# A change to a kernel

A Trainium2 kernel in raw Bass. Each change is traced through the code before it is run; then its result is given, and at the end why.

## The inputs

The reference program's inputs, by name, type and shape:

~~~text
x: float32 [128, 64, 128]
ctx_1024: float32 [128, 64, 128]
mask_1x1xSxS2_if1: int32 [1, 1, 64, 64]
mask_BxS2_if1: int32 [128, 64]
g_xattn: float32 [4]
g_ffn: float32 [4]
L0_xattn_Wq: float32 [128, 128]
L0_xattn_Wk: float32 [128, 128]
L0_xattn_Wv: float32 [128, 128]
L0_xattn_Wp: float32 [128, 128]
L0_xattn_bp: float32 [128]
L0_ffn_ln_gamma: float32 [128]
L0_ffn_ln_beta: float32 [128]
L0_ffn_router_w: float32 [8, 128]
L0_ffn_gate_up_w: float32 [8, 768, 128]
L0_ffn_down_w: float32 [8, 128, 384]
L0_ffn_shared_gate_up_w: float32 [256, 128]
L0_ffn_shared_down_w: float32 [128, 128]
L1_xattn_Wq: float32 [128, 128]
L1_xattn_bq: float32 [128]
L1_xattn_Wk: float32 [128, 128]
L1_xattn_bk: float32 [128]
L1_xattn_Wv: float32 [128, 128]
L1_xattn_bv: float32 [128]
L1_xattn_Wo: float32 [128, 128]
L1_xattn_bo: float32 [128]
L1_ffn_gate_w: float32 [8, 128]
L1_ffn_gate_b: float32 [8]
L1_ffn_rms_w: float32 [8]
L1_ffn_w1: float32 [8, 128, 256]
L1_ffn_b1: float32 [8, 256]
L1_ffn_w2: float32 [8, 256, 128]
L1_ffn_b2: float32 [8, 128]
L2_xattn_w_q: float32 [128, 128]
L2_xattn_w_k: float32 [128, 128]
L2_xattn_w_v: float32 [128, 128]
L2_xattn_w_o: float32 [128, 128]
L2_ffn_weight: float32 [128, 128]
L2_ffn_bias: float32 [128]
L3_xattn_Wq: float32 [16, 128, 8]
L3_xattn_bq: float32 [16, 8]
L3_xattn_Wk: float32 [16, 128, 8]
L3_xattn_bk: float32 [16, 8]
L3_xattn_Wv: float32 [16, 128, 8]
L3_xattn_bv: float32 [16, 8]
L3_xattn_Wo: float32 [128, 128]
L3_xattn_bo: float32 [128]
L3_ffn_router_w: float32 [8, 128]
L3_ffn_w1: float32 [8, 512, 128]
L3_ffn_b1: float32 [8, 512]
L3_ffn_w2: float32 [8, 128, 512]
L3_ffn_b2: float32 [8, 128]
~~~

## The kernel

This version passes the check below. Parts that the changes do not touch are left out, as marked.

~~~python
from contextlib import ExitStack
import numpy as np
import concourse.bass as bass
from concourse import mybir
F32 = mybir.dt.float32
F16 = mybir.dt.float16
BF16 = mybir.dt.bfloat16
F8 = mybir.dt.float8e4
I32 = mybir.dt.int32
ALU = mybir.AluOpType
ACT = mybir.ActivationFunctionType
AX = mybir.AxisListType.X
P = 128
BATCH, SEQ, D = 128, 64, 128
H, DH = 16, 8
# ... lines 16 to 18 left out
CW = LT * P
CHUNKS = TILES // LT
# ... lines 21 to 51 left out
def program(nc, a, out):
    xg = nc.dram_tensor("xg", (XROWS, XW), F32, kind="Internal").ap()
    yg = nc.dram_tensor("yg", (YROWS, D), F32, kind="Internal").ap()
    rawd = nc.dram_tensor("rawd", (2, 2, P, CW), F32, kind="Internal").ap()
    with ExitStack() as ctx:
# ... lines 57 to 91 left out
        vsum = sb("vsum", [P, 2, CW])
# ... lines 93 to 183 left out
        raw_ok, raw_ld = map(sem, ("raw_ok", "raw_ld"))
        raw_st = [sem("raw_st0"), sem("raw_st1")]
# ... lines 186 to 214 left out
        def val(i, u, per, plus):
            return per * u + plus if i is None else i * (2 * per) + (per * u + plus)
# ... lines 217 to 219 left out
        def xs(i, u, t, n=1):
            if i is None:
                return x_sb[:, (u * LT + t) * D:(u * LT + t + n) * D]
            return x_sb[:, bass.ds(i * (2 * CW) + (u * LT + t) * D, n * D)]
        def ctx_count(lay, i, u):
            n = 16 * (lay * (10 - u % 2) + u // 2 + 1)
            return n if i is None else i * 16 + n
        def v_ready(e, lay, i, u):
            if lay == 0:
                e.wait_ge(v_ok, val(i, u, 1, 1))
            else:
                e.wait_ge(q_ev, val(i, u, QUSES[lay], qbase(lay) + 2))
        def qbase(lay):
            return NP * sum(QUSES[:lay]) + (lay + 1 if lay else 0)
        def ahead(u, s, by):
            return u + (s + by) // LT, (s + by) % LT
        def v3(ap, n):
            return ap.rearrange("p (a b) -> p a b", a=n)
        block = ctx.enter_context(nc.Block())
        @block.sync
        def _(sp):
            nconst = [0]
            def load(dst, src, s=const_in, **kw):
                sp.dma_start(dst, src, **kw).then_inc(s, 16)
                nconst[0] += s is const_in
            x_tiles = x_sb[:, 0:TILES * D].rearrange("p (t d) -> p t d", d=D)
            x_dram = a["x"].rearrange("(t p) d -> p t d", p=P)
            load(x_tiles[:, 0:LT, :], x_dram[:, 0:LT, :], x_in)
            for dst, name in ((ident, "ident"), (cosk, "cosk"), (sink, "sink"), (cosv, "cosv"), (sinv, "sinv"),
                              (vec, "vec"), (b1, "b1")):
                load(dst[:, :], a[name])
            load(rows[:, :, :], a["rows"])
            load(b2[:, :], a["b2"])
            load(rw[:, :, :], a["rw"])
            load(rbc[:, :, :], a["rbc"].broadcast_to([P, 4, E]))
            load(bias2[:, :], a["L2_bias"].broadcast_to([P, D]))
            load(wqs[:, 0, :], a["L2_w"])
            load(tri[:, :], a["tri"])
            load(tcon[:, :], a["tcon"].broadcast_to([P, 32 + NB + E * E]))
            load(tokc[:, :], a["tokc"])
            load(tg[:, :], a["gates"].broadcast_to([P, 8]))
            for b in range(2):
                load(m_int[b * SEQ:(b + 1) * SEQ, 0, 0, :], a["mask_qk"])
            assert nconst[0] == N_CONST
            sp.wait_ge(init, N_INIT)
            def attention(lay):
                load(w_att[:, 0:6 if lay == 0 else 4, :], a[f"watt{lay}"], watt_in)
                def load_ffn():
                    load(wsh if lay == 0 else w_ffn[:, 0:a["wffn1"].shape[1]], a[f"wffn{lay}"], wffn_in, max_dma_last_dim=8192)
                def ctx_load(i, u):
                    if i is None:
                        src = a["ctxT"][:, u * CW:(u + 1) * CW]
                        if u >= 2:
                            v_ready(sp, lay, i, u - 2)
                    else:
                        src = a["ctxT"][:, bass.ds(sp.snap(i * (2 * CW) + u * CW), CW)]
                        v_ready(sp, lay, i, u - 2)
                    sp.dma_start(ctxT[:, u % 2, :], src).then_inc(ctx_in[u % 2], 16)
                def spread_k(i, u):
                    b = u % 2
                    if lay == 0:
                        sp.wait_ge(kt_ok, val(i, u, 1, 1))
                    else:
# ... lines 283 to 288 stand in the diff
                    for b in range(2):
                        src = a["mask_bk"][:, b, at, :]
                        sp.dma_start(m_int[:, b, :, :], src.broadcast_to([P, LT, SEQ])).then_inc(mask_in, 16)
                def y_load(i, u):
                    m = MO[0]
                    if i is None:
                        src = yg[u * 2 * CW:(u + 1) * 2 * CW, :]
                        if u >= 2:
                            sp.wait_ge(m["c_ok"], u - 1)
                    else:
                        src = yg[bass.ds(sp.snap(i * (4 * CW) + u * 2 * CW), 2 * CW), :]
                        sp.wait_ge(m["c_ok"], val(i, u, 1, -1))
                    sp.dma_start(yin[u % 2], src.rearrange("(t p c) d -> p t c d", p=P, c=2)).then_inc(m[f"yi{u % 2}"], 16)
                if lay == 1:
                    y_load(None, 0)
                    y_load(None, 1)
                ctx_load(None, 0)
                ctx_load(None, 1)
                if lay == 0:
                    load(x_tiles[:, LT:, :], x_dram[:, LT:, :], x_rest)
                spread_k(None, 0)
                if lay == 2:
                    masks(None, 0)
                    masks(None, 1)
                ctx_load(None, 2)
                spread_k(None, 1)
# ... lines 315 to 320 stand in the diff
                    if lay == 2:
                        masks(i, u + 2)
                    spread_k(i, u + 2)
                if lay == 1:
                    y_load(None, 2)
                turn(None, 0)
                turn(None, 1)
                with sp.Fori(0, (CHUNKS - 6) // 2) as i:
                    turn(i, 2)
# ... lines 330 to 335 stand in the diff
                sp.wait_ge(ctx_in[0], 160 * (lay + 1))
                sp.wait_ge(ctx_in[1], 144 * (lay + 1))
            def experts(lay):
                m = MO[lay]
                sp.wait_ge(m["tab"], 1)
                for x in range(E):
                    row = sp.value_load(padrow[0:1, x:x + 1], min_val=0, max_val=XROWS - SLOT)
                    sp.dma_start(xg[bass.ds(row, SLOT), :], a["pads"][x * SLOT:(x + 1) * SLOT, :]).then_inc(pad_done, 16)
                sp.wait_ge(pad_done, 16 * E * (1 + lay // 3))
                for k in range(4):
                    sp.wait_ge(m[f"sd{k}"], 16 * 2 * GT * (NG // 4))
                def rows_in(j):
                    b = j % RBUF
                    if j >= RBUF:
                        sp.wait_ge(m["t_ps"], j - RBUF + 1)
                        sp.wait_ge(m["row"], 4 * (j - RBUF + 1))
                    row = sp.value_load(table[0:1, j, 0:1], min_val=0, max_val=XROWS - SLOT)
                    sp.dma_start(xin[:, b, :, :], xg[bass.ds(row, SLOT), :].rearrange("(t p) d -> p t d", p=P))                        .then_inc(m[f"xl{b}"], 16)
                for j in range(NB):
                    rows_in(j)
            def results_in():
                m = MO[3]
                for u in range(CHUNKS):
                    if u >= 4:
                        sp.wait_ge(m["c_ok"], u - 3)
                    sp.dma_start(yfin[u % 4], yg[u * 2 * CW:(u + 1) * 2 * CW, :].rearrange("(t p c) d -> p t c d", p=P, c=2))\
                        .then_inc(m[f"yi{u % 4}"], 16)
            attention(0)
            barrier(sp, 0)
            barrier(sp, 1)
            experts(0)
            barrier(sp, 2)
            attention(1)
            barrier(sp, 3)
            barrier(sp, 4)
            attention(2)
            barrier(sp, 5)
            attention(3)
            barrier(sp, 6)
            experts(3)
            barrier(sp, 7)
            results_in()
        @block.gpsimd
        def _(pool):
            e = pool
            for s in CREDITED:
                e.sem_inc(s, K0)
            n_init = [0]
            def fill(ap, v):
                e.memset(ap, v).then_inc(init, 1)
                n_init[0] += 1
            fill(x_sb[:, TILES * D:], 0.0)
            fill(mhalf[:, :], -0.5)
            fill(ones[:, :], 1.0)
# ... lines 390 to 436 left out
            def y_sum(i, u):
                m = MO[0]
                e.wait_ge(m[f"yi{u % 2}"], 16 * (u // 2 + 1) if i is None else i * 16 + 16 * (u // 2 + 1))
                e.tensor_tensor(yin[u % 2][:, :, 0, :], yin[u % 2][:, :, 0, :], yin[u % 2][:, :, 1, :], ALU.add)\
                    .then_inc(m["y2"], 1)
            def attention(lay):
# ... lines 443 to 454 left out
                def turn(i, u):
# ... lines 456 to 459 left out
                    if i is not None or u + 2 <= CHUNKS:
# ... lines 461 to 605 left out
        def _(act):
# ... lines 607 to 611 left out
            def xt(ph, i, u):
                n = val(i, u, 1, ph * NP + 1)
                e.wait_ge(xt_ps, n)
                if i is not None or u >= 2:
# ... lines 616 to 626 left out
            def k_out(lay, i, u):
                n0 = lay * NK
                if i is not None or u + n0 > 0:
                    e.wait_ge(kexp_in, val(i, u, 16 * H, 16 * H * n0))
                if i is not None or u >= 2:
                    e.wait_ge(s_ps, val(i, u - 1, LT, K0 + lay * NS))
                kw = {} if lay in (0, 2) else {"bias": vec[:, (1 if lay == 1 else 4):(2 if lay == 1 else 5)]}
                q_use(lay, i, u, 0, kT[:, :], **kw)
                if lay == 0:
                    if i is not None or u > 0:
                        e.wait_ge(v_ok, val(i, u, 1, 0))
                    q_use(lay, i, u, 1, kv_rot[:, :])
            def v_out(lay, i, u):
                if lay == 0:
                    if i is not None or u > 0:
                        e.wait_ge(v_ok, val(i, u, 1, 0))
                    q_use(lay, i, u, 2, v32[:, :])
                    e.wait_ge(kt_ok, val(i, u, 1, 1))
                    q_use(lay, i, u, 3, kv_rot[:, :])
                    return
                e.wait_ge(q_ps, val(i, u, 3, qbase(lay) + 2))
                if i is not None or u >= 2:
                    e.wait_ge(pv_ps, val(i, u - 1, LT, K0 + lay * TILES))
                for par in range(2):
                    rows_ = slice(64 * par, 64 * par + 64)
                    ins = e.activation(v2[rows_, u % 2, :, :].rearrange("p t (x y) -> p (t x) y", y=32)[:, :, DH * par:DH * par + DH],
                                       v3(psY[rows_, :], 64), ACT.Copy)
                ins.then_inc(q_ev, 1)
            def v_place(u):
                e.wait_ge(rope1, 5 * u + 5)
                if u >= 2:
                    e.wait_ge(pv_ps, val(None, u - 1, LT, K0))
                for par in range(2):
                    rows_ = slice(64 * par, 64 * par + 64)
                    m = e.activation(v2[rows_, u % 2, :, :].rearrange("p t (x y) -> p (t x) y", y=32)[:, :, DH * par:DH * par + DH],
                                     v3(v32[rows_, :], 64), ACT.Copy)
                m.then_inc(v_ok, 1)
            def q_out(lay, i, u):
                if i is not None or u >= 2:
                    e.wait_ge(s_ps, val(i, u - 1, LT, K0 + lay * NS))
                kw = {} if lay in (0, 2) else {"bias": vec[:, (8 if lay == 1 else 9):(9 if lay == 1 else 10)]}
                q_use(lay, i, u, QUSES[lay] - 1, qT[:, u % 2, :], scale=ATTN_SCALE, **kw)
            def exps(lay, i, u, s):
                e.wait_ge(s_sub, val(i, u, LT, K0 + lay * NS + s + 1))
                e.activation(sc[:, s % 2], sc[:, s % 2], ACT.Exp).then_inc(p_ok, 1)
            def p_high(lay, i, u, s):
                e.wait_ge(t_ps, val(i, u, LT, K0 + lay * NT + s + 1))
                e.wait_ge(pv_ps, val(i, u, LT, K0 + lay * TILES + s - 1))
                e.activation(pT[:, s % 2, :], psT[:, :], ACT.Copy).then_inc(pt_ok, 1)
            def heads_out(lay, i, u, h):
                e.wait_ge(pv_ps, val(i, u, LT, K0 + lay * TILES + 2 * h + 2))
                if h == 0 and (i is not None or u > 0 or lay > 0):
                    n = 16 * (lay * (CHUNKS // 2) + (u + 1) // 2)
                    e.wait_ge(raw_st[(u + 1) % 2], n if i is None else i * 16 + n)
                e.activation(raw[:, :, 2 * P * h:2 * P * h + 2 * P], psO[:, :].rearrange("p (a n) -> p a n", a=2), ACT.Copy)\
                    .then_inc(raw_ok, 1)
                if h == 1:
# ... lines 684 to 696 stand in the diff
                e.activation(rden[:, :], vsum[:, 1, :], ACT.Ln).then_inc(ln_d, 1)
                e.wait_ge(ln_d, val(i, u, 1, lay * CHUNKS + 1))
                e.activation(rden[:, :], rden[:, :], ACT.Exp, scale=-1.0).then_inc(rd_ok, 1)
            def bias_out(lay):
                if lay == 2:
                    return
                if lay != 0:
                    e.activation(kv_rot[:, 0:P], ident[:, :], ACT.Identity, bias=vec[:, (2 if lay == 1 else 5):(3 if lay == 1 else 6)],
                                 scale=0.0).then_inc(bv_ok, 1)
                e.wait_ge(gb_ps, lay - lay // 3 + 1)
                e.activation(gbo[:, :], psX[:, 0:D], ACT.Copy, scale=tg[:, lay:lay + 1]).then_inc(gb_ok, 1)
            def attention(lay):
                e.preload_act_table_set("natural_log_exp_and_others")
                bias_out(lay)
                k_out(lay, None, 0)
                v_out(lay, None, 0)
                xt(ATT[lay], None, 0)
                q_out(lay, None, 0)
                k_out(lay, None, 1)
                xt(ATT[lay], None, 1)
                exps(lay, None, 0, 0)
                exps(lay, None, 0, 1)
                p_high(lay, None, 0, 0)
                def turn(i, u):
                    for s in range(LT):
                        if s == 1:
                            q_out(lay, i, u + 1)
                        if s == 3 and (i is not None or u + 2 <= CHUNKS):
                            xt(ATT[lay], i, u + 2)
                        if s == 2 and (i is not None or u > 0):
                            inverse(lay, i, u - 1)
                        p_high(lay, i, *ahead(u, s, 1))
# ... lines 729 to 737 stand in the diff
                turn(None, 0)
                turn(None, 1)
                with e.Fori(0, (CHUNKS - 4) // 2) as i:
                    turn(i, 2)
# ... lines 742 to 748 stand in the diff
                    e.wait_ge(FQ["q8"], val(i, u, 1, -2))
                    if u >= 4:
                        e.wait_ge(FQ["y_ps"], val(i, u, 1, -3))
                    e.sem_inc(s_go, 1)
                    e.activation(xq16[:, :], xq8[:, :], ACT.Copy).then_inc(FQ["q16"], 1)
                def y_out(i, u):
                    e.wait_ge(FQ["y_ps"], val(i, u, 1, -2))
                    if u >= 4:
                        e.wait_ge(FQ["x"], val(i, u, 1, -3))
                    e.activation(y16[:, :], psQ[:, :], ACT.Copy).then_inc(FQ["y16"], 1)
                e.preload_act_table_set("natural_log_exp_and_others")
                k_out(lay, None, 0)
                v_out(lay, None, 0)
                xt(ATT[lay], None, 0)
                q_out(lay, None, 0)
                k_out(lay, None, 1)
                xt(ATT[lay], None, 1)
                exps(lay, None, 0, 0)
                exps(lay, None, 0, 1)
                p_high(lay, None, 0, 0)
                def turn(i, u):
                    inside = u < CHUNKS
                    quantised = 3 <= u < CHUNKS + 3
                    for s in range(LT):
                        if s == 1 and inside:
                            q_out(lay, i, u + 1)
                        if s == 3 and u + 2 <= CHUNKS:
                            xt(ATT[lay], i, u + 2)
                        if s == 2 and 0 < u <= CHUNKS:
                            inverse(lay, i, u - 1)
                        if inside:
                            p_high(lay, i, *ahead(u, s, 1))
# ... lines 781 to 789 stand in the diff
                        if s % 2 == 1 and inside:
                            heads_out(lay, i, u, s // 2)
                    if quantised:
                        y_out(i, u)
                for u in range(4):
                    turn(None, u)
                with e.Fori(0, (CHUNKS - 6) // 2) as i:
                    turn(i, 4)
                    turn(i, 5)
                for u in range(CHUNKS - 2, CHUNKS + 3):
                    turn(None, u)
            def attention_routed(lay):
                m = MO[lay]
                def turned(c):
                    e.wait_ge(m["xt_ps"], c + 1)
                    if c >= 1:
                        e.wait_ge(m["r_ps"], c)
                    if lay == 0:
                        e.activation(xTd[lay][:, :], psX[:, :], ACT.Identity, bias=vec[:, 7:8], scale=vec[:, 6:7])\
                            .then_inc(m["xt_sb"], 1)
                    else:
                        e.activation(xTd[lay][:, :], psX[:, :], ACT.Copy).then_inc(m["xt_sb"], 1)
                def logits_out(c):
                    e.wait_ge(m["r_ps"], c + 1)
                    if c >= 2:
                        e.wait_ge(m["seq"], MSTEPS[lay] * (c // 2 - 1) + 2)
                    b = c % 2 * LT * E
                    e.activation(lgt[:, b:b + LT * E], psX[:, 0:LT * E], ACT.Copy).then_inc(m["lg"], 1)
                def expo(g):
                    e.wait_ge(m["seq"], MSTEPS[lay] * g + 2)
                    e.activation(mlg[:, 1, :], mlg[:, 0, :], ACT.Exp).then_inc(m["exp"], 1)
                def expo2(g):
                    e.wait_ge(m["seq"], MSTEPS[lay] * g + 13)
                    e.activation(mcol[:, 6, :], mcol[:, 5, :], ACT.Exp).then_inc(m["exp"], 1)
                def rank_out(g):
                    e.wait_ge(m["rank_ps"], g + 1)
                    if g >= 1:
                        e.wait_ge(m["seq"], MSTEPS[lay] * (g - 1) + 21)
                    e.activation(rnk[:, :], psX[:, GT * E:2 * GT * E], ACT.Copy).then_inc(m["rk"], 1)
                e.preload_act_table_set("natural_log_exp_and_others")
                bias_out(lay)
                k_out(lay, None, 0)
                v_out(lay, None, 0)
                xt(ATT[lay], None, 0)
                q_out(lay, None, 0)
                if lay == 0:
                    v_place(0)
                k_out(lay, None, 1)
                xt(ATT[lay], None, 1)
                exps(lay, None, 0, 0)
                exps(lay, None, 0, 1)
                p_high(lay, None, 0, 0)
                for u in range(CHUNKS + 4):
                    inside = u < CHUNKS
                    c = u - 3
                    for s in range(LT):
                        if s == 0 and u >= 5 and u % 2 == 1:
                            expo((u - 5) // 2)
                        if s == 1 and inside:
                            q_out(lay, None, u + 1)
                        if s == 3 and u >= 5 and u % 2 == 1:
                            rank_out((u - 5) // 2)
                            if lay == 0:
                                expo2((u - 5) // 2)
                        if s == 3 and u + 2 <= CHUNKS:
                            xt(ATT[lay], None, u + 2)
                        if s == 2 and 0 < u <= CHUNKS:
                            inverse(lay, None, u - 1)
                        if inside:
                            p_high(lay, None, *ahead(u, s, 1))
# ... lines 860 to 875 stand in the diff
                f = FF[1]
                e.wait_ge(f["r_seq"], val(i, u, RSTEPS[1], REXP[1][0]))
                e.activation(rt[:, 4, :], rt[:, 3, :], ACT.Exp, scale=2.0 * float(np.sqrt(E))).then_inc(f["r_exp"], 1)
            def feed_forward(lay):
                if lay == 2:
                    return
                ph = FFP[lay]
                f, nb = FF[lay], sum(GROUPS[lay])
                def block_act(i, u, hb):
                    n = u * nb + hb
                    e.wait_ge(f["up_ps"], val(i, u, nb, K0 + hb + 1))
                    e.wait_ge(f["dn_ps"], val(i, u, nb, K0 + hb - 3))
                    e.activation(hbuf[:, n % 4, :], psU[n % 4], ACT.Gelu, bias=b1[:, hb:hb + 1]).then_inc(f["act_ok"], 1)
                e.wait_ge(b2_ps, 1)
                e.activation(gbo[:, :], psY[:, 0:D], ACT.Copy).then_inc(b2_ok, 1)
                xt(ph, None, 0)
                route_exp(None, 0)
                with e.Fori(0, CHUNKS // 2) as i:
                    for u in range(2):
                        for hb in range(nb):
                            block_act(i, u, hb)
                            if hb == 4:
                                xt(ph, i, u + 1)
                            if hb == 10:
                                route_exp(i, u + 1)
            def shared_expert():
                def xt_in(c):
                    e.wait_ge(sh_t, CHUNKS + c + 1)
                    if c >= 2:
                        e.wait_ge(su_ps, c - 1)
                    e.activation(xT[:, c % 2, :], psX[:, :], ACT.Identity, bias=vec[:, 7:8], scale=vec[:, 6:7]).then_inc(sh_xt, 1)
                def silu(c):
                    e.wait_ge(su_ps, c + 1)
                    if c >= 2:
                        e.wait_ge(su_h, c - 1)
                    e.activation(sg[:, c % 2, :], psU[2 * (c % 2)], ACT.Silu).then_inc(su_act, 1)
                xt_in(0)
                xt_in(1)
                for c in range(CHUNKS):
                    silu(c)
                    if c + 2 < CHUNKS:
                        xt_in(c + 2)
            def experts(lay):
                m, n = MO[lay], HB[lay]
                def turned(j):
                    e.wait_ge(m["t_ps"], j + 1)
                    if j >= 2:
                        e.wait_ge(m["up_ps"], (j - 1) if lay == 0 else 2 * (j - 1))
                    if lay == 0:
                        e.activation(xgT[:, j % 2, :], psX[:, 0:SLOT], ACT.Identity, bias=vec[:, 7:8], scale=vec[:, 6:7])\
                            .then_inc(m["t_sb"], 1)
                    else:
                        e.activation(xgT[:, j % 2, :], psX[:, 0:SLOT], ACT.Copy).then_inc(m["t_sb"], 1)
# ... lines 929 to 990 left out
        def _(pe):
# ... lines 992 to 994 left out
            def ln_t(ph, i, u):
                n = val(i, u, 1, ph * NP + 1)
                e.wait_ge(ln_xn, n)
                if ph in ATT and (i is not None or u >= 4):
                    e.wait_ge(x_up, val(i, u - 4, 1, K0 + ATT.index(ph) * CHUNKS + 1))
                if ph in ATT and i is None and u in (1, 2, 3):
                    e.wait_ge(xt_sb, ph * NP + u)
                if ph not in ATT and (i is not None or u > 0):
# ... lines 1003 to 1006 left out
            def q_free(lay, i, u, j):
                n0 = qbase(lay) + j
                if i is not None or QUSES[lay] * u + n0 > 0:
# ... lines 1010 to 1058 left out
            def weigh(lay, i, u, s):
                b = u % 2
                if s == 0:
                    v_ready(e, lay, i, u)
                if s % 2 == 0 and (i is not None or lay + u + s > 0):
                    e.wait_ge(raw_ok, val(i, u, 2, lay * 2 * CHUNKS + s // 2))
                e.wait_ge(pt_ok, val(i, u, LT, lay * NT + s + 1 + K0))
                for half in range(2):
                    for hi in range(2):
                        for c in range(4):
                            at = (c + 4 * hi) * P + 64 * half
                            to = hi * 2 * P + s % 2 * P + 64 * half
                            m = e.matmul(psO[32 * c:32 * c + 32, to:to + 64],
                                         v2[:, b, 2 * s + half, 64 * c + 32 * hi:64 * c + 32 * hi + 32],
                                         pT[:, s % 2, at:at + 64], start=True, stop=True)
                m.then_inc(pv_ps, 1)
            def bias_row(lay):
                if lay == 2:
                    return
                if lay != 0:
                    e.wait_ge(bv_ok, lay - lay // 3)
                    e.matmul(psX[:, 0:D], kv_rot[:, 0:P], w_att[:, 3, :], start=True, stop=False)
                e.matmul(psX[:, 0:D], ones[0:1, :], rows[0:1, lay, :], start=(lay == 0), stop=True).then_inc(gb_ps, 1)
                e.wait_ge(gb_ok, lay - lay // 3 + 1)
            def out_proj(lay, i, u):
                e.wait_ge(at_sb, val(i, u, 1, lay * CHUNKS + 1 + K0))
                if i is not None or u + 3 <= CHUNKS:
                    e.wait_ge(xt_sb, val(i, u + 3, 1, ATT[lay] * NP + 1))
                elif u >= 1:
                    e.wait_ge(x_up, val(i, u, 1, lay * CHUNKS + K0))
                for t in range(LT):
                    m = e.matmul(psX[:, t * D:(t + 1) * D], aT[:, t * P:(t + 1) * P], w_att[:, 3, :], start=True, stop=True)
                m.then_inc(y_ps, 1)
            def attention(lay):
                e.wait_ge(watt_in, 16 * (lay + 1))
                bias_row(lay)
                k_proj(lay, None, 0)
                v_proj(lay, None, 0)
                ln_t(ATT[lay], None, 0)
                q_proj(lay, None, 0)
                k_proj(lay, None, 1)
                ln_t(ATT[lay], None, 1)
                scores(lay, None, 0, 0)
                scores(lay, None, 0, 1)
                p_turn(lay, None, 0, 0)
                def turn(i, u):
                    for s in range(LT):
                        scores(lay, i, *ahead(u, s, 2))
                        if s == 1:
                            q_proj(lay, i, u + 1)
                        if s == 3 and (i is not None or u + 2 <= CHUNKS):
                            ln_t(ATT[lay], i, u + 2)
                        p_turn(lay, i, *ahead(u, s, 1))
# ... lines 1112 to 1118 stand in the diff
                turn(None, 0)
                turn(None, 1)
                with e.Fori(0, (CHUNKS - 4) // 2) as i:
                    turn(i, 2)
                    turn(i, 3)
                turn(None, CHUNKS - 2)
                turn(None, CHUNKS - 1)
                out_proj(lay, None, CHUNKS - 1)
            def attention_quantised(lay):
                def turn_x(i, u):
                    e.wait_ge(FQ["xn"], val(i, u, 1, -2))
                    e.wait_ge(x_up, val(i, min(u, CHUNKS + 1), 1, K0 + lay * CHUNKS - 1))
                    for t in range(LT):
                        m = e.transpose(psX[:, t * P:(t + 1) * P], xnq[:, t, :], ident[:, :])
                    m.then_inc(FQ["t_ps"], 1)
                def linear(i, u):
                    if u >= CHUNKS:
                        e.wait_ge(FQ["y16"], u - 3)
                    e.wait_ge(FQ["q16"], val(i, u, 1, -2))
                    e.wait_ge(q_ev, val(i, min(u + 2, CHUNKS + 1), QUSES[lay], qbase(lay) + 1))
                    for t in range(LT):
                        m = e.matmul(psQ[:, t * D:(t + 1) * D], xq16[:, t * P:(t + 1) * P], wq16[:, :], start=True, stop=True)
                    m.then_inc(FQ["y_ps"], 1)
                e.wait_ge(wq_ok, 8)
                e.wait_ge(watt_in, 16 * (lay + 1))
                k_proj(lay, None, 0)
                v_proj(lay, None, 0)
                ln_t(ATT[lay], None, 0)
                q_proj(lay, None, 0)
                k_proj(lay, None, 1)
                ln_t(ATT[lay], None, 1)
                scores(lay, None, 0, 0)
                scores(lay, None, 0, 1)
                p_turn(lay, None, 0, 0)
                def turn(i, u):
                    inside = u < CHUNKS
                    quantised = 3 <= u < CHUNKS + 3
                    for s in range(LT):
                        if inside:
                            scores(lay, i, *ahead(u, s, 2))
                        if s == 1 and inside and u >= 4:
                            e.wait_ge(FQ["y16"], val(i, u, 1, -3))
                        if s == 1 and inside:
                            q_proj(lay, i, u + 1)
                        if s == 1 and quantised:
                            turn_x(i, u)
                        if s == 3 and quantised:
                            e.wait_ge(FQ["q8"], val(i, u, 1, -2))
                        if s == 3 and u + 2 <= CHUNKS:
                            ln_t(ATT[lay], i, u + 2)
                        if inside:
                            p_turn(lay, i, *ahead(u, s, 1))
# ... lines 1171 to 1177 stand in the diff
                        if s == 3 and 0 < u <= CHUNKS:
                            out_proj(lay, i, u - 1)
                for u in range(4):
                    turn(None, u)
                with e.Fori(0, (CHUNKS - 6) // 2) as i:
                    turn(i, 4)
                    turn(i, 5)
                for u in range(CHUNKS - 2, CHUNKS + 3):
                    turn(None, u)
            def attention_routed(lay):
                m = MO[lay]
                def turn_x(c):
                    e.wait_ge(m["xn"], c + 1)
                    e.wait_ge(x_up, K0 + lay * CHUNKS + c + 2 if c + 2 <= CHUNKS else K0 + (lay + 1) * CHUNKS)
                    for t in range(LT):
                        mm = e.transpose(psX[:, t * P:(t + 1) * P], ring[c // 2 % 4][:, c % 2 * LT + t, 0:D], ident[:, :])
                    mm.then_inc(m["xt_ps"], 1)
                def route(c):
                    e.wait_ge(m["xt_sb"], c + 1)
                    for t in range(LT):
                        mm = e.matmul(psX[:, t * E:(t + 1) * E], xTd[lay][:, t * P:(t + 1) * P], rw[:, 0 if lay == 0 else 2, :],
                                      start=True, stop=True)
                    mm.then_inc(m["r_ps"], 1)
                def rank(g):
                    e.wait_ge(m["seq"], MSTEPS[lay] * g + 18)
                    out8 = psX[:, GT * E:2 * GT * E].rearrange("p (t x) -> p t x", t=GT)
                    e.matmul(out8, tri16[:, :], mask16[:, :, :], start=True, stop=False)
                    for t in range(GT - 1):
                        e.matmul(out8[:, t + 1:, :], ones16[:, :], mask16[:, t:t + 1, :].broadcast_to([P, GT - 1 - t, E]),
                                 start=False, stop=False, skip_group_check=True)
                    e.matmul(out8, ones16[:, :], macc[:, lay // 3, g % 2, :].rearrange("p (a x) -> p a x", a=1)
                             .broadcast_to([P, GT, E]), start=False, stop=True).then_inc(m["rank_ps"], 1)
                e.wait_ge(watt_in, 16 * (lay + 1))
                bias_row(lay)
                k_proj(lay, None, 0)
                v_proj(lay, None, 0)
                ln_t(ATT[lay], None, 0)
                q_proj(lay, None, 0)
                k_proj(lay, None, 1)
                ln_t(ATT[lay], None, 1)
                scores(lay, None, 0, 0)
                scores(lay, None, 0, 1)
                p_turn(lay, None, 0, 0)
                for u in range(CHUNKS + 4):
                    inside = u < CHUNKS
                    c = u - 3
                    for s in range(LT):
                        if inside:
                            scores(lay, None, *ahead(u, s, 2))
                        if s == 1 and inside:
                            q_proj(lay, None, u + 1)
                        if s == 1 and 0 <= c < CHUNKS:
                            turn_x(c)
                        if s == 2 and 0 <= c < CHUNKS:
                            route(c)
                        if s == 3 and 0 <= c < CHUNKS:
                            e.wait_ge(m["lg"], c + 1)
                        if s == 3 and u >= 5 and u % 2 == 1:
                            rank((u - 5) // 2)
                        if inside:
                            p_turn(lay, None, *ahead(u, s, 1))
                        if s == 3 and u >= 5 and u % 2 == 1:
                            e.wait_ge(m["rk"], (u - 5) // 2 + 1)
                        if s == 3 and u + 2 <= CHUNKS:
                            ln_t(ATT[lay], None, u + 2)
                        if inside:
# ... lines 1244 to 1250 stand in the diff
                e.wait_ge(m["seq"], MSTEPS[lay] * (NG - 1) + 20)
                e.matmul(psO[:, 0:E], ones16[:, :], macc[:, lay // 3, NG % 2, :], start=True, stop=True).then_inc(m["cnt_ps"], 1)
            def router(i, u):
                f = FF[1]
                e.wait_ge(xt_sb, val(i, u, 1, FFP[1] * NP + 1))
                if i is not None or u > 0:
                    e.wait_ge(f["r_seq"], val(i, u - 1, RSTEPS[1], REXP[1][0]))
                for t in range(LT):
                    m = e.matmul(psQ[:, t * E:(t + 1) * E], xT[:, u % 2, t * P:(t + 1) * P], rw[:, 1, :],
                                 start=True, stop=True)
                m.then_inc(f["r_ps"], 1)
            def shared_expert():
                def turn_in(c):
                    e.wait_ge(sh_n, CHUNKS + c + 1)
                    if c >= 1:
                        e.wait_ge(sh_xt, CHUNKS + c)
                    for t in range(LT):
                        m = e.transpose(psX[:, t * P:(t + 1) * P], xnb[c % 2][:, t, :], ident[:, :])
                    m.then_inc(sh_t, 1)
                def up(c):
                    e.wait_ge(sh_xt, CHUNKS + c + 1)
                    if c >= 2:
                        e.wait_ge(su_h, c - 1)
                    x = xT[:, c % 2, :]
                    e.matmul(psU[2 * (c % 2)], wsh[:, 0:P], x, start=True, stop=True)
                    e.matmul(psU[2 * (c % 2) + 1], wsh[:, P:2 * P], x, start=True, stop=True).then_inc(su_ps, 1)
                def down(c):
                    e.wait_ge(su_h, c + 1)
                    if c >= 2:
                        e.wait_ge(su_x, c - 1)
                    for t in range(LT):
                        m = e.matmul(psG[c % 2][:, t * D:(t + 1) * D], hbuf[:, c % 2, t * P:(t + 1) * P], wsh[:, 2 * P:3 * P],
                                     start=True, stop=True)
                    m.then_inc(sd_ps, 1)
                turn_in(0)
                turn_in(1)
                up(0)
                for c in range(CHUNKS):
                    if c + 2 < CHUNKS:
                        turn_in(c + 2)
                    if c + 1 < CHUNKS:
                        up(c + 1)
                    down(c)
            def experts(lay):
                m, n = MO[lay], HB[lay]
                def turn_x(j):
                    b = j % RBUF
                    e.wait_ge(m[f"xl{b}"], 16 * (j // RBUF + 1))
                    if j >= 1:
                        e.wait_ge(m["t_sb"], j)
                    for t in range(2):
                        mm = e.transpose(psX[:, t * P:(t + 1) * P], xin[:, b, t, 0:D], ident[:, :])
                    mm.then_inc(m["t_ps"], 1)
# ... lines 1304 to 1402 left out
        def _(dve):
# ... lines 1404 to 1438 left out
            def ln_apply(ph, i, u):
# ... lines 1440 to 1442 left out
                if i is not None or ph * NP + u > 0:
# ... lines 1444 to 1449 left out
            def shift(lay, i, u, s):
# ... lines 1451 to 1453 left out
                src = v3(psS[:, :], H)
                e.tensor_reduce(mx[:, :], src, AX, ALU.max).then_inc(s_max, 1)
                e.wait_ge(s_max, n)
                e.tensor_tensor(sc[:, s % 2], src, over_keys(mx[:, :]), ALU.subtract).then_inc(s_sub, 1)
            def normalise(lay, i, u):
                e.wait_ge(y_ps, val(i, u, 1, K0 + lay * CHUNKS))
                e.wait_ge(raw_ld, val(i, u, 32, 32 * (lay * CHUNKS + 1)))
                e.wait_ge(rd_ok, val(i, u, 1, lay * CHUNKS + 1))
                e.tensor_tensor(aT[:, :], vsum[:, 0, :], rden[:, :], ALU.mult).then_inc(at_sb, 1)
# ... lines 1463 to 1481 left out
            def attention(lay):
# ... lines 1483 to 1494 left out
                def turn(i, u):
                    more = i is not None or u + 2 <= CHUNKS
                    for s in range(LT):
# ... lines 1498 to 1500 left out
                        if s == 0:
                            if lay == 1 and u + 2 < CHUNKS:
                                combine(i, u + 2)
                            if i is not None or u >= 2:
# ... lines 1505 to 1511 left out
                        if s == 2 and (i is not None or u > 0):
# ... lines 1513 to 1523 left out
            def attention_quantised(lay):
# ... lines 1525 to 1561 left out
                def turn(i, u):
                    inside = u < CHUNKS
                    for s in range(LT):
                        if inside:
                            shift(lay, i, *ahead(u, s, 2))
                        if s == 0:
                            if 2 <= u < CHUNKS + 2:
                                x_update(lay, i, u - 2)
                            if inside:
# ... lines 1571 to 1593 left out
            def attention_routed(lay):
# ... lines 1595 to 1700 left out
                for u in range(CHUNKS + 5):
# ... lines 1702 to 1704 left out
                    inside = u < CHUNKS
                    for s in range(LT):
                        if inside:
# ... lines 1708 to 2015 left out
~~~

## The check

Each version is built for the chip and then run in the instruction-level simulator with its race detector on. The run must end, and the outputs must be finite and agree with the reference within bounds. A version can fail by a data race, a semaphore race, a deadlock, NaN or inf, wrong values, a read of memory that it has not written, or a refusal by the build. The simulator fills memory that was never written with NaN and refuses most reads of bytes that still belong to an earlier tile.

## Change 1, to the kernel above

~~~diff
--- before.py
+++ after.py
@@ -283,6 +283,13 @@
                         sp.wait_ge(q_ev, val(i, u, QUSES[lay], qbase(lay) + 1))
                     for h in range(H):
                         sp.dma_start(kexp[DH * h:DH * h + DH, b, h % PAIRS, :], kT[DH * h:DH * h + DH, :]).then_inc(kexp_in, 16)
+                def heads_in(i, u):
+                    b = u % 2
+                    e_ = 16 * (lay * (CHUNKS // 2) + u // 2 + 1)
+                    sp.wait_ge(raw_st[b], e_ if i is None else i * 16 + e_)
+                    src = rawd[b].rearrange("h (c v j) n -> (h c) v j n", c=4, v=2)
+                    for v in (1, 0):
+                        sp.dma_start(vsum[:, v, :], src[:, v, :, :]).then_inc(raw_ld, 16)
                 def masks(i, u):
                     at = slice(u * LT, u * LT + LT) if i is None else bass.ds(sp.snap(i * (2 * LT) + u * LT), LT)
                     sp.wait_ge(m_ok, val(i, u, 1, 1))
@@ -315,6 +322,8 @@
                 if lay in (0, 1):
                     load_ffn()
                 def turn(i, u):
+                    if i is not None or u > 0:
+                        heads_in(i, u - 1)
                     ctx_load(i, u + 3)
                     if lay == 1 and u + 3 < CHUNKS:
                         y_load(i, u + 3)
@@ -330,6 +339,7 @@
                     turn(i, 3)
                 for u in range(CHUNKS - 4, CHUNKS):
                     turn(None, u)
+                heads_in(None, CHUNKS - 1)
                 sp.wait_ge(kexp_in, 16 * H * NK * (lay + 1))
                 if lay == 2:
                     sp.wait_ge(mask_in, 32 * NK)
@@ -684,13 +694,6 @@
                     e.wait_ge(raw_ok, val(i, u, 2, lay * 2 * CHUNKS + 2))
                     e.wait_ge(at_sb, val(i, u, 1, K0 + lay * CHUNKS))
                     e.dma_start(rawd[u % 2].rearrange("h p n -> p h n"), raw[:, :, :]).then_inc(raw_st[u % 2], 16)
-            def heads_in(lay, i, u):
-                b = u % 2
-                n = 16 * (lay * (CHUNKS // 2) + u // 2 + 1)
-                e.wait_ge(raw_st[b], n if i is None else i * 16 + n)
-                src = rawd[b].rearrange("h (c v j) n -> (h c) v j n", c=4, v=2)
-                for v in (1, 0):
-                    e.dma_start(vsum[:, v, :], src[:, v, :, :]).then_inc(raw_ld, 16)
             def inverse(lay, i, u):
                 e.wait_ge(raw_ld, val(i, u, 32, 32 * (lay * CHUNKS + 1)))
                 e.wait_ge(at_sb, val(i, u, 1, K0 + lay * CHUNKS))
@@ -729,9 +732,7 @@
                         exps(lay, i, *ahead(u, s, 2))
                         if s == 0:
                             v_out(lay, i, u + 1)
-                        if s == 0 and (i is not None or u > 0):
-                            heads_in(lay, i, u - 1)
-                        if s == 2:
+                        if s == 1:
                             k_out(lay, i, u + 2)
                         if s % 2 == 1:
                             heads_out(lay, i, u, s // 2)
@@ -742,7 +743,6 @@
                     turn(i, 3)
                 turn(None, CHUNKS - 2)
                 turn(None, CHUNKS - 1)
-                heads_in(lay, None, CHUNKS - 1)
                 inverse(lay, None, CHUNKS - 1)
             def attention_quantised(lay):
                 def to16(i, u):
@@ -781,9 +781,7 @@
                             exps(lay, i, *ahead(u, s, 2))
                         if s == 0 and inside:
                             v_out(lay, i, u + 1)
-                        if s == 0 and 0 < u <= CHUNKS:
-                            heads_in(lay, i, u - 1)
-                        if s == 2 and inside:
+                        if s == 1 and inside:
                             k_out(lay, i, u + 2)
                         if s == 2 and quantised:
                             to16(i, u)
@@ -860,16 +858,14 @@
                             exps(lay, None, *ahead(u, s, 2))
                         if s == 0 and inside:
                             v_out(lay, None, u + 1)
-                        if s == 0 and 0 < u <= CHUNKS:
-                            heads_in(lay, None, u - 1)
+                        if s == 1 and inside:
+                            k_out(lay, None, u + 2)
                         if s == 1 and 0 <= c < CHUNKS:
                             turned(c)
                         if s == 2 and 0 <= c < CHUNKS:
                             logits_out(c)
                         if s == 2 and inside and lay == 0:
                             v_place(u + 1)
-                        if s == 2 and inside:
-                            k_out(lay, None, u + 2)
                         if s % 2 == 1 and inside:
                             heads_out(lay, None, u, s // 2)
             def route_exp(i, u):
@@ -1112,7 +1108,7 @@
                         weigh(lay, i, u, s)
                         if s == 0:
                             v_proj(lay, i, u + 1)
-                        if s == 2:
+                        if s == 1:
                             k_proj(lay, i, u + 2)
                         if s == 3 and (i is not None or u > 0):
                             out_proj(lay, i, u - 1)
@@ -1171,7 +1167,7 @@
                             weigh(lay, i, u, s)
                         if s == 0 and inside:
                             v_proj(lay, i, u + 1)
-                        if s == 2 and inside:
+                        if s == 1 and inside:
                             k_proj(lay, i, u + 2)
                         if s == 3 and quantised:
                             linear(i, u)
@@ -1244,7 +1240,7 @@
                             weigh(lay, None, u, s)
                         if s == 0 and inside:
                             v_proj(lay, None, u + 1)
-                        if s == 2 and inside:
+                        if s == 1 and inside:
                             k_proj(lay, None, u + 2)
                         if s == 3 and 0 < u <= CHUNKS:
                             out_proj(lay, None, u - 1)
~~~

### Trace

1. Hunks in order, without judgement.
 - SP `attention`: new `heads_in(i, u)`; waits `raw_st[b]`, reads `rawd[b]`, writes `vsum[:, 1, :]` then `vsum[:, 0, :]`, two increments of 16 on `raw_ld`.
 - SP `turn`: `heads_in(i, u - 1)` placed first when `i is not None or u > 0`.
 - SP tail: `heads_in(None, CHUNKS - 1)` after the last turn.
 - ACT: `heads_in(lay, i, u)` deleted, with its `raw_st` wait.
 - ACT `attention`: its call removed; `k_out(lay, i, u + 2)` moves from `s == 2` to `s == 1`; the tail call is removed.
 - ACT `attention_quantised`: the same two edits.
 - ACT `attention_routed`: the same, with `k_out` now ahead of `turned`, `logits_out` and `v_place(u + 1)`.
 - PE `attention`, `attention_quantised`, `attention_routed`: `k_proj(u + 2)` moves from `s == 2` to `s == 1`.

2. SP `heads_in` counts. The wait is `e_ = 16 * (lay * (CHUNKS // 2) + u // 2 + 1)`, plus `i * 16` inside the loop.
 - `turn(None, 1)` calls chunk 0: b = 0, value 16 for lay 0.
 - `turn(i, 2)` calls u = 1, chunk 2i+1: b = 1, value 16(i+1), and that chunk is store number i+1 of its parity.
 - `turn(i, 3)` calls u = 2, chunk 2i+2: b = 0, value 16(i+2), correct.
 - The tail call covers CHUNKS-1.
 Every chunk is loaded once, and `raw_ld` rises by 32 per chunk as `val(i, u, 32, 32 * (lay * CHUNKS + 1))` expects. The counting closes.

3. Can the SP load overwrite `vsum` while the previous chunk is still read? The load of chunk u waits `raw_st` of chunk u. The store of chunk u is issued on ACT after `e.wait_ge(at_sb, val(i, u, 1, K0 + lay * CHUNKS))`, which needs `normalise(u - 1)` finished. `normalise(u - 1)` itself waits `rd_ok`, which comes after the `Ln` read of `vsum[:, 1, :]`. Both readers are therefore finished before the store starts, and the full 16 on `raw_st[b]` comes after that. The overwrite question is closed by the `at_sb` wait.

4. Does `rawd[b]` get rewritten while SP's load still reads it? Store u targets the buffer of chunk u-2. Store u waits for `normalise(u - 1)`, which follows `normalise(u - 2)`, and that waits `raw_ld` for chunk u-2. Closed. The waits on `raw_ld` cannot be met early either, because load u+1 cannot begin before `normalise(u)` has ended.

5. Does the in-order SP stream block itself? SP turn u first needs store u-1, issued on ACT at `s == 3` of turn u-1. Before it SP has already issued `spread_k(u + 1)` in turn u-1. PE's `scores` in turn u-1 reach only chunk u, whose spread was issued in SP turn u-2. `inverse(u - 1)` at `s == 2` of ACT turn u needs the load at the head of SP turn u. No cycle appears from this move by itself.

6. The moved `k_proj` and `k_out`: use order of the projection PSUM. The old order per turn was v(u+1), q(u+1), k(u+2). In the new one PE does `q_proj` early in `s == 1` and `k_proj` after `weigh` in `s == 1`; ACT does `q_out` first and `k_out` later in `s == 1`. The order v, q, k is kept.

7. `kexp` reuse: `k_out(u + 2)` waits `s_ps` at `val(i, u + 1, LT, ...)`, all scores through chunk u. PE issues `scores(lay, i, *ahead(u, 1, 2))` = (u, 3) at the start of `s == 1`, ahead of `k_proj`. That wait can be met at the new place.

8. Other waits inside `k_out`. For lay 0 there is more:
 `if i is not None or u > 0: e.wait_ge(v_ok, val(i, u, 1, 0))`, then `q_use(lay, i, u, 1, kv_rot[:, :])`. With i None, `val` gives `u`. So `k_out(0, None, 2)` waits `v_ok >= 2`.
 Who increments `v_ok`? `v_place(u)` ends in `m.then_inc(v_ok, 1)`, on ACT. In lay 0 it is called as `v_place(0)` in the prologue and as `v_place(u + 1)` at `if s == 2 and inside and lay == 0`.

9. ACT by hand, `attention_routed(0)`:
 - Prologue: `k_out(0)` skips the wait; `v_out(0)` skips it; `v_place(0)` brings `v_ok` to 1; `k_out(1)` needs 1 and passes.
 - u = 0, s = 0: `p_high`, `exps`, and `v_out(1)` needs `v_ok >= 1`, passes.
 - u = 0, s = 1: `q_out(1)`, `p_high(0, 2)`, `exps(0, 3)`, then `k_out(0, None, 2)` needs `v_ok >= 2`.
 - u = 0, s = 2: `v_place(1)` would bring `v_ok` to 2.
 The wait at s = 1 stands ahead of its increment in the same ACT stream. The engine pages of the Trainium skill describe ACT as strict FIFO, so `v_place(1)` cannot pass it. In the earlier text `v_place(u + 1)` was printed before `k_out(u + 2)` in `s == 2`, so it ran first.

10. Could something else raise `v_ok`? The remaining Pool and DVE lines are left out. The targets are one per chunk (`v_ready` waits `val(i, u, 1, 1)` = u+1), and `v_place(u)` supplies exactly one per chunk. An additional increment would let `v_ready` pass before chunk u's values are placed. A `K0` credit is also unlikely: credited waits carry `K0` and the `v_ok` waits do not.

11. Is lay 0 really routed? `attention_routed` contains `if lay == 0: v_place(0)`, and `MO[lay]` with `experts(0)` and `experts(3)` matches. ACT's generic `attention` has no `v_place`, so lay 0 can only run in the routed form.

12. Remaining places: for lays 1, 2 and 3 `k_out` has no `v_ok` wait, so the move closes there. `heads_out` no longer shares ACT with the loads, and its own waits remain.

13. Forecast: the SP move of `heads_in` is ordered soundly. The first fault met is in layer 0, turn 0: ACT waits at `k_out(2)` for a `v_ok` increment that only its own later `v_place(1)` gives. It occurs on every schedule, so a deadlock is expected.

Verdict before the run: it deadlocks (chance of passing: 3 in 100).

### Result

The version deadlocked.

~~~text
DeadlockException: Deadlock detected!
simulate(): machine quiescent with 17 timeline(s) still parked — deadlock:
  core 0 I-115: parked on SemWait { wait: SyncWait { sync_type: semaphore, id: 124, ant_name: Some("v_ok"), wait_mode: sem_ge_imm, wait_value: Some(2), wait_reg: None }, receive_overhead_ns: 0 }
  core 0 I-13285: parked on SemWait { wait: SyncWait { sync_type: semaphore, id: 136, ant_name: Some("raw_ok"), wait_mode: sem_ge_imm, wait_value: Some(1), wait_reg: None }, receive_overhead_ns: 12 }
  core 0 I-26336: parked on SemWait { wait: SyncWait { sync_type: semaphore, id: 125, ant_name: Some("s_ps"), wait_mode: sem_ge_imm, wait_value: Some(10), wait_reg: None }, receive_overhead_ns: 11 }
  core 0 I-3780: parked on SemWait { wait: SyncWait { sync_type: semaphore, id: 121, ant_name: Some("q_ev"), wait_mode: sem_ge_imm, wait_value: Some(12), wait_reg: None }, receive_overhead_ns: 35 }
[cut]
~~~

## Trying a fix

Step 9 found it: `I-115` parks on `v_ok`, `wait_value: Some(2)`. The repair must put `v_place(u + 1)` first; layer 0's `k_out` and `k_proj` return to `s == 2`, because an earlier `v_place` would depend on left-out `rope1` lines. No other layer has this slip.

~~~diff
--- before.py
+++ after.py
@@ -859,6 +859,4 @@
                         if s == 0 and inside:
                             v_out(lay, None, u + 1)
-                        if s == 1 and inside:
-                            k_out(lay, None, u + 2)
                         if s == 1 and 0 <= c < CHUNKS:
                             turned(c)
@@ -867,4 +865,6 @@
                         if s == 2 and inside and lay == 0:
                             v_place(u + 1)
+                        if s == (2 if lay == 0 else 1) and inside:
+                            k_out(lay, None, u + 2)
                         if s % 2 == 1 and inside:
                             heads_out(lay, None, u, s // 2)
@@ -1241,5 +1241,5 @@
                         if s == 0 and inside:
                             v_proj(lay, None, u + 1)
-                        if s == 1 and inside:
+                        if s == (2 if lay == 0 else 1) and inside:
                             k_proj(lay, None, u + 2)
                         if s == 3 and 0 < u <= CHUNKS:
~~~

`v_place(1)` now raises `v_ok` to 2 before `k_out(2)` waits for it, and PE keeps the matching use order. The SP loads and the earlier K projection of the other layers stay. In layer 3 `turned` precedes `k_out`, as `turn_x` precedes `k_proj` on PE. No count changes. The remaining risk is a second fault in the moved loads, or in the earlier K steps against left-out Pool and DVE lines; a pass is more likely. Chance of passing: 84 in 100.

The patched version passed the check.

The run confirms that layer 0 ends once `k_out` again follows `v_place`; the patched version was not run on a chip. The patch cures the fault but gives up the earlier K step in layer 0. `v_place(u + 1)` at `s == 1`, ahead of `k_out`, is another place; the try passed it over because of left-out `rope1` lines. The PE hunk and layer 3's `k_out` behind `turned` were not tested alone.

## Why change 1 failed

The rule comes from the code: a wait must not precede, in one engine's stream, the only increment that meets it. The Trainium skill calls ScalarE's queue strict FIFO. Before the change, the printed order within `s == 2` protected these lines.

A chip would hang too, since an in-order ACT stream cannot reach `v_place(1)`; not run on a chip.

The trace in hindsight. Step 9 decided it. Step 10 rested partly on a guess, since the Pool and DVE lines and the `CREDITED` list are left out; the message settles that nothing else raised `v_ok` to 2 in time. Step 5's finding, that SP's new `heads_in` does not block its own stream, is borne out for the simulator by the patched version, which keeps that move. Steps 6, 7 and 12, on the earlier `k_proj` and `k_out`, are borne out there for layers 1, 2 and 3; the patched version keeps layer 0's at `s == 2`, so its run says nothing of the earlier place in that layer.

To carry over. When a block is moved earlier in one engine's in-order stream, list every wait inside it, including those under a layer condition, and check that each needed increment issued by the same engine still comes before it, with the counts of the first trip.
